# A change to a kernel

A Trainium2 kernel in raw Bass. Each change is traced through the code before it is run; then its result is given, and at the end why.

## The inputs

From the reference program:

~~~python
kernel_name = 'mk_xattn_ffn_d1_seqx_r8_581a45'
~~~

The reference program's inputs, by name, type and shape:

~~~text
x: float32 [16, 128, 256]
ctx_2048: float32 [16, 128, 256]
L0_xattn_theta_w: float32 [64, 128]
L0_xattn_theta_b: float32 [64]
L0_xattn_phi_w: float32 [64, 128]
L0_xattn_phi_b: float32 [64]
L0_xattn_g_w: float32 [64, 128]
L0_xattn_g_b: float32 [64]
L0_xattn_ln_gamma: float32 [64, 256]
L0_xattn_ln_beta: float32 [64, 256]
L0_xattn_out_w: float32 [128, 64]
L0_xattn_out_b: float32 [128]
L0_ffn_Wg: float32 [16, 256]
L0_ffn_W1: float32 [16, 176, 256]
L0_ffn_W3: float32 [16, 176, 256]
L0_ffn_W2: float32 [16, 256, 176]
L0_ffn_Ws1: float32 [352, 256]
L0_ffn_Ws3: float32 [352, 256]
L0_ffn_Ws2: float32 [256, 352]
~~~

## The kernel

This version passes the check below. Parts that the changes do not touch are left out, as marked.

~~~python
from contextlib import ExitStack
import numpy as np
import concourse.bass as bass
from concourse import mybir
ALU = mybir.AluOpType
ACT = mybir.ActivationFunctionType
AX = mybir.AxisListType
F32 = mybir.dt.float32
F16 = mybir.dt.float16
I32 = mybir.dt.int32
U32 = mybir.dt.uint32
P = 128
B = 16
T = 256
L = 64
NE = 16
NU = NE + 2
NF = 176
FC = NF // 2
NG = 4
TOPG = 2
TOPK = 4
EPS = 1e-5
# ... lines 24 to 45 stand in the diff
        def sem(name):
            return stack.enter_context(nc.semaphore(name))
        def span(at, n):
            return slice(at, at + n) if isinstance(at, int) else bass.ds(at, n)
        def wait(eng, s, n):
            if not isinstance(n, int) or n > 0:
                eng.wait_ge(s, n)
        def own_wait(eng):
            eng.nop(nofuse=True)
        par = sb("par", [P, NCOLS])
        hal = sb("hal", [P, 3 * P], F16)
        ident16, tri16, ones16 = hal[:, 0:P], hal[:, P:2 * P], hal[:, 2 * P:3 * P]
        def c(name, rows=P):
            a, b = COLS[name]
# ... lines 60 to 69 stand in the diff
        st1 = sb("st1", [P, B, 6])
        mv1 = sb("mv1", [P, B, 2])
        r1 = sb("r1", [P, B])
        xn = sb("xn", [P, 2, T])
        th = sb("th", [L, 2, T])
        ph = sb("ph", [L, 2, T])
        g_sb = sb("g_sb", [P, 2, 2 * L])
# ... lines 77 to 95 left out
        xn2 = sb("xn2", [P, 2, T])
        Q = 4
# ... lines 98 to 103 left out
        score = sb("score", [P, Q * NE])
# ... lines 105 to 108 left out
        gsel = sb("gsel", [P, Q * NG])
        gsub = sb("gsub", [P, Q * NG])
        masked = sb("masked", [P, Q * NE])
        top8 = sb("top8", [P, Q * 8])
        repl = sb("repl", [P, Q * NE])
        sel = sb("sel", [P, Q * NE])
# ... lines 115 to 130 stand in the diff
        nt_i = sb("nt_i", [P, NE], I32)
        nt_s = sb("nt_s", [P, NE], I32)
        nt_f = sb("nt_f", [P, NE])
        ntc = sb("ntc", [P, NE])
        te = sb("te", [1, NT])
        tst0 = sb("tst0", [1, NT])
# ... lines 137 to 142 stand in the diff
        hh = sb("hh", [P, 2, 2 * NF], F16)
# ... lines 144 to 154 stand in the diff
        par_in, ctx_in_s, wst_in0, wst_in1 = sem("par_in"), sem("ctx_loaded"), sem("wst_in0"), sem("wst_in1")
        x_in = [sem(f"x_in{i}") for i in range(4)]
        wst_in = [wst_in0, wst_in1]
        names = ("stat_done aggr_done r1_eps r1_done wg_hi wg_lo base_set xn_ready xc_ready tp_mm thph_ready g_mm g_ready s_mm max_ready "
                 "p_ready pt_mm pt_ready rs_ready t_mm tx_ready ts_done ta_done tmv_ready st_mm gmv_done vneg_ready "
# ... lines 160 to 173 stand in the diff
        def pipeline(eng, step):
            for s in range(FIRST):
                step(s, s)
            with eng.Fori(FIRST, LAST - 3, 4) as i:
                for v in range(4):
                    step(i + v, v)
            for s in range(LAST, STEPS):
                step(s, s % 4)
        def does(s, lag):
# ... lines 183 to 196 stand in the diff
            for u in range(2):
                step(0, u)
            with eng.Fori(1, B) as b:
                for u in range(2):
                    step(b, u)
# ... lines 202 to 205 left out
        U, H, Y = [TP, GP], [SP_, PT], [TS, HO]
        X16 = [b.bitcast(F16)[:, 0:4 * P] for b in (XB, LB)]
        H16 = [h.bitcast(F16)[0:FC, 0:4 * P] for h in H]
        block = stack.enter_context(nc.Block())
        @block.sync
        def _(sp):
# ... lines 212 to 217 left out
            for n in range(4):
                sp.dma_start(x3[:, 4 * n:4 * n + 4, :], xv[:, 4 * n:4 * n + 4, :]).then_inc(x_in[n], 16)
            sp.dma_start(c3, cv).then_inc(ctx_in_s, 16)
            def load_weights(e, j):
                wait(sp, S["wl_ready"], e - 1)
                sp.dma_start(wst13[:, j, :], w13_in[span(e, 1), :, :].rearrange("a p f -> (a p) f")).then_inc(wst_in[j], 16)
                sp.dma_start(wst2[:, j, :], w2_in[span(e, 1), :, :].rearrange("a p f -> (a p) f")).then_inc(wst_in[j], 16)
            for e in range(2):
                load_weights(e, e)
            with sp.Fori(2, NU - 1, 2) as e:
# ... lines 228 to 254 stand in the diff
            act.wait_ge(par_in, 32)
# ... lines 256 to 263 stand in the diff
                A(th[:, j, :], TP[0:L, 0:T], ACT.Identity, bias=c("thb", L))
                A(ph[:, j, :], TP[0:L, T:2 * T], ACT.Identity, bias=c("phb", L)).then_inc(S["thph_ready"], 1)
            def exps(b, j):
                act.wait_ge(S["max_ready"], b + 1)
                wait(act, S["pt_mm"], b - 1)
                wait(act, S["rs_ready"], b - 1)
# ... lines 270 to 273 left out
            def copy_pT(b, j):
                act.wait_ge(S["pt_mm"], b + 1)
                wait(act, S["t_mm"], b - 1)
                A(pT[:, j, :], PT, ACT.Copy).then_inc(S["pt_ready"], 1)
            def relu(b, j):
                act.wait_ge(S["ht_mm"], b + 1)
                wait(act, S["o_mm"], b - 1)
# ... lines 281 to 287 stand in the diff
                if does(s, 2):
                    high(s - 2, v % 2)
                if does(s, 0):
                    exps(s, v % 2)
                if does(s, 1):
                    relu(s - 1, (v + 1) % 2)
                if does(s, 0):
                    copy_pT(s, v % 2)
                weights_high(s, v)
                if routes(s, v):
                    act.wait_ge(S["route_z"], s - 1)
                    A(qe[:, :], qz[:, :], ACT.Exp).then_inc(S["route_e"], 4)
# ... lines 300 to 306 stand in the diff
                wait(act, G["ht_mm"], n - 1)
                A(hh[:, j, 0:NF], hid[:, j, :], ACT.Copy).then_inc(G["hhi_ready"], 1)
            def sstep(b, u):
                n = 2 * b + u
                if shared(n, 0):
# ... lines 312 to 326 stand in the diff
        @block.tensor
        def _(pe):
            mm, tr = nc.tensor.matmul, nc.tensor.transpose
            ident = c("ident")
            pe.wait_ge(par_in, 32)
            pe.wait_ge(ctx_in_s, 16)
            def project(b, j):
                wait(pe, S["thph_ready"], b)
                mm(TP[0:L, 0:T], c("thw"), ctx_all[:, span(b * T, T)], start=True, stop=True)
                pe.wait_ge(S["xn_ready"], b + 1)
                mm(TP[0:L, T:2 * T], c("phw"), xn[:, j, :], start=True, stop=True).then_inc(S["tp_mm"], 1)
                wait(pe, S["g_ready"], b)
# ... lines 339 to 363 left out
            def mean_all(b, j):
                pe.wait_ge(S["tmv_ready"], b + 1)
                mm(TS[:, 2 * L:2 * L + 2], c("mean"), tmv[:, j, :], start=True, stop=True).then_inc(S["st_mm"], 1)
            def transpose_h(b, j):
                pe.wait_ge(S["hpre_ready"], b + 1)
                wait(pe, S["xr_ready"], b)
                own_wait(pe)
                for h in range(2):
                    i = tr(HO[0:L, h * P:(h + 1) * P], hpre[:, j, h * L:(h + 1) * L], ident)
                i.then_inc(S["ht_mm"], 1)
            def project_out(b, j):
                pe.wait_ge(S["hr_ready"], b + 1)
                mm(HO[:, T:2 * T], c("outw", L), hr[:, j, :], start=True, stop=True).then_inc(S["o_mm"], 1)
            def transpose_rows(b):
# ... lines 378 to 384 stand in the diff
                wait(pe, S["lg_ready"], b)
                if u == 0 and (not isinstance(b, int) or b > 0):
                    pe.wait_ge(S["pre_read"], b)
                for k in range(4):
                    for w in range(2):
                        i = mm(LB[:, u * NE:(u + 1) * NE], xT_all[:, span((b * 4 + k) * P, P)],
# ... lines 391 to 402 left out
            def step(s, v):
                j, k = v % 2, (v + 1) % 2
                if does(s, 0):
                    project(s, j)
                if does(s, 1):
                    attend(s - 1, k)
                if does(s, 2):
                    transpose_rows(s - 2)
                if does(s, 0):
                    scores(s, j)
                if does(s, 1):
                    mean_all(s - 1, k)
                if does(s, 2):
                    if not isinstance(s, int) or s == 2:
                        pe.wait_ge(S["wg_lo"], 1)
                    router(s - 2, (v + 2) % 4)
                if does(s, 1):
                    transpose_h(s - 1, k)
                if does(s, 0):
                    transpose_p(s, j)
                if does(s, 1):
                    project_out(s - 1, k)
# ... lines 425 to 453 stand in the diff
            def sstep(b, u):
# ... lines 455 to 493 stand in the diff
                    dve.wait_ge(x_in[b // 4], 16)
                V.bn_stats(st1[:, b, :], x_all[:, b * T:(b + 1) * T]).then_inc(S["stat_done"], 1)
            for b in range(B):
# ... lines 497 to 503 stand in the diff
            V.scalar_tensor_tensor(wg16[:, :, NE:2 * NE], c("wg").rearrange("p (k e) -> p k e", e=NE), WS,
                                   wg16[:, :, 0:NE], ALU.mult, ALU.subtract).then_inc(S["wg_lo"], 1)
            dve.wait_ge(S["r1_done"], 1)
            def normalise(b, j):
                wait(dve, S["g_mm"], b - 1)
                V.tensor_scalar(xn[:, j, :], x_all[:, span(b * T, T)], mv1[:, span(b, 1), 0:1].rearrange("p a c -> p (a c)"),
                                r1[:, span(b, 1)], ALU.subtract, ALU.mult).then_inc(S["xn_ready"], 1)
            def values(b, j):
                dve.wait_ge(S["g_mm"], b + 1)
                wait(dve, S["t_mm"], b - 1)
                V.tensor_tensor(g_sb[:, j, :], GP[:, 0:2 * L], c("gb"), ALU.add).then_inc(S["g_ready"], 1)
            def row_max(b, j):
                dve.wait_ge(S["s_mm"], b + 1)
                wait(dve, S["p_ready"], b - 1)
# ... lines 518 to 540 left out
                V.scalar_tensor_tensor(hc[:, j, :], tx[:, j, :], gmv[:, j, 0:1], c("gamma"), ALU.subtract, ALU.mult).then_inc(S["hc_done"], 1)
# ... lines 542 to 545 left out
                V.scalar_tensor_tensor(hpre[:, j, :], hc[:, j, :], trs[:, j:j + 1], c("beta"), ALU.mult, ALU.add).then_inc(S["hpre_ready"], 1)
            def residual(b, j):
                dve.wait_ge(S["o_mm"], b + 1)
                dve.wait_ge(S["xc_ready"], b + 1)
                xs = x_all[:, span(b * T, T)]
                V.scalar_tensor_tensor(xs, HO[:, T:2 * T], c("outb"), xs, ALU.add, ALU.add).then_inc(S["xr_ready"], 1)
            def stats2(b, j):
                dve.wait_ge(S["xr_ready"], b + 1)
                own_wait(dve)
                V.bn_stats(st2[:, j, :], x_all[:, span(b * T, T)]).then_inc(S["st2_done"], 1)
                dve.wait_ge(S["st2_done"], b + 1)
                wait(dve, S["r2_ready"], b - 1)
                own_wait(dve)
                V.bn_aggr(mv2[:, j, :], st2[:, j, :]).then_inc(S["mv2_ready"], 1)
            def normalise2(b, j):
                dve.wait_ge(S["r2_ready"], b + 1)
                wait(dve, S["hi_ready"], b - 1)
                V.tensor_scalar(xn2[:, j, :], x_all[:, span(b * T, T)], mv2[:, j, 0:1], r2[:, j:j + 1],
# ... lines 564 to 570 stand in the diff
                V.tensor_copy(xT_all[:, span(b * 4 * P, 4 * P)], XB16).then_inc(S["xt_ready"], 1)
            def logits(b, u):
                dve.wait_ge(S["l_mm"], b + 1)
                V.tensor_scalar(lg[:, u * NE:(u + 1) * NE], LB[:, u * NE:(u + 1) * NE], 1 / WS, None, ALU.mult).then_inc(S["lg_ready"], 1)
# ... lines 575 to 584 stand in the diff
                def after(n):
                    dve.wait_ge(S["route_v"], r0 + n)
                def bc(a, n):
                    return a.unsqueeze(2).broadcast_to([P, a.shape[1], n])
                lg3, z3, e3, sc3, m3 = (rows3(a, NE) for a in (lg, qz, qe, score, masked))
                dve.wait_ge(S["lg_ready"], s - 1)
                V.tensor_reduce(qm[:, :], lg3, AX.X, ALU.max).then_inc(S["route_v"], 1)
                after(1)
                V.tensor_tensor(z3, lg3, bc(qm[:, :], NE), ALU.subtract).then_inc(S["route_z"], 4)
                dve.wait_ge(S["route_e"], s - 1)
                V.tensor_reduce(qs[:, :], e3, AX.X, ALU.add).then_inc(S["route_v"], 1)
                after(2)
                V.reciprocal(qr[:, :], qs[:, :]).then_inc(S["route_v"], 1)
                after(3)
                V.tensor_tensor(sc3, e3, bc(qr[:, :], NE), ALU.mult).then_inc(S["route_v"], 1)
                after(4)
                V.tensor_reduce(gmax[:, :], rows3(score, NG), AX.X, ALU.max).then_inc(S["route_v"], 1)
# ... lines 602 to 608 left out
                V.tensor_tensor(e4, other, own, ALU.is_equal).then_inc(S["route_v"], 1)
# ... lines 610 to 613 left out
                V.tensor_tensor(gcmp[:, :], gcmp[:, :], geq[:, :], ALU.add).then_inc(S["route_v"], 1)
                after(8)
                V.tensor_reduce(grank[:, :], gcmp[:, :].rearrange("p (g h) -> p g h", h=NG), AX.X, ALU.add).then_inc(S["route_v"], 1)
                after(9)
                V.tensor_scalar(gsel[:, :], grank[:, :], float(TOPG), None, ALU.is_lt)
                V.tensor_scalar(gsub[:, :], grank[:, :], float(TOPG), -1.0, ALU.is_lt, ALU.add).then_inc(S["route_v"], 1)
                after(10)
                mg, sg = rows3(masked, NG), rows3(score, NG)
                V.tensor_tensor(mg, sg, bc(gsel[:, :], NG), ALU.mult).then_inc(S["route_v"], 1)
                after(11)
                V.tensor_tensor(mg, mg, bc(gsub[:, :], NG), ALU.add).then_inc(S["route_v"], 1)
# ... lines 625 to 637 left out
                V.tensor_tensor(sel[:, :], masked[:, :], repl[:, :], ALU.subtract).then_inc(S["route_v"], 1)
                after(16)
                V.tensor_scalar(sel16[:, :], sel[:, :], 2.0, None, ALU.is_ge).then_inc(S["sel_ready"], 4)
                V.tensor_scalar(sel[:, :], sel[:, :], 2.0, None, ALU.is_ge).then_inc(S["route_v"], 1)
                after(17)
                V.tensor_tensor_scan(cum[:, :], c("carry"), sel[:, :], 0.0, ALU.mult, ALU.add).then_inc(S["route_v"], 1)
                after(18)
                V.tensor_tensor(cum[:, :], cum[:, :], sel[:, :], ALU.mult).then_inc(S["route_v"], 1)
                after(19)
                k4 = onek[:, :].rearrange("p (q k e) -> p q k e", q=Q, k=TOPK)
                v4 = onev[:, :].rearrange("p (q k e) -> p q k e", q=Q, k=TOPK)
                by_k = lambda a: rows3(a, NE).unsqueeze(2).broadcast_to([P, Q, TOPK, NE])
# ... lines 650 to 659 stand in the diff
                after(23)
                V.tensor_tensor(base[:, :], base[:, :], LB[:, 128:128 + NE], ALU.add).then_inc(S["pre_read"], 4)
                V.tensor_tensor(v4, k4, by_k(slot), ALU.mult).then_inc(S["route_v"], 1)
                after(24)
                V.tensor_reduce(slot_f[:, span(col, Q * TOPK)], onev[:, :].rearrange("p (q e) -> p q e", e=NE), AX.X, ALU.add).then_inc(S["route_v"], 4)
                after(RV)
                V.tensor_copy(slot_k[:, span(col, Q * TOPK)], slot_f[:, span(col, Q * TOPK)]).then_inc(S["slot_ready"], 4)
            def step(s, v):
                j, k = v % 2, (v + 1) % 2
                if does(s, 0):
                    normalise(s, j)
                if does(s, 2):
                    normalise2(s - 2, j)
                if does(s, 1):
                    latent(s - 1, k)
                if does(s, 0):
                    values(s, j)
                if does(s, 2):
                    low(s - 2, j)
                if does(s, 0):
                    row_max(s, j)
                if does(s, 1):
                    latent_norm(s - 1, k)
                if does(s, 2):
                    copy_xT(s - 2)
                if does(s, 1):
                    latent_out(s - 1, k)
                weights_low(s, v)
                if does(s, 2):
                    logits(s - 2, (v + 2) % 4)
                if does(s, 1):
                    residual(s - 1, k)
                    stats2(s - 1, k)
                if routes(s, v):
                    route(s)
            pipeline(dve, step)
            tv = [0]
            def link(i):
                tv[0] += 1
                i.then_inc(S["table_v"], 1)
                dve.wait_ge(S["table_v"], tv[0])
            dve.wait_ge(S["pre_read"], B)
            link(V.tensor_tensor(cnt[:, :], base[:, :], c("base"), ALU.subtract))
            V.tensor_copy(cnt_i[:, :], cnt[:, :]).then_inc(S["counts_ready"], 1)
# ... lines 704 to 711 left out
            ends = ntc[0:1, :].unsqueeze(1).broadcast_to([1, NT, NE])
            link(V.tensor_tensor(i3, ends, c("tau", 1).unsqueeze(2).broadcast_to([1, NT, NE]), ALU.is_le))
            link(V.tensor_reduce(te[:, :], i3, AX.X, ALU.add))
            link(V.tensor_tensor(c3, i3, ends, ALU.mult))
# ... lines 716 to 785 stand in the diff
            pool.wait_ge(par_in, 32)
            pool.wait_ge(S["aggr_done"], B)
            G.tensor_scalar(r1[:, :], mv1[:, :, 1:2].rearrange("p b c -> p (b c)"), EPS, None, ALU.add).then_inc(S["r1_eps"], 1)
            pool.wait_ge(S["r1_eps"], 1)
            G.tensor_tensor(r1[:, :], r1[:, :], c("half"), ALU.pow).then_inc(S["r1_done"], 1)
            pool.wait_ge(ctx_in_s, 16)
            half = c("half")[:, 0:1]
            for s in range(STEPS + 1):
                if does(s, 0):
                    b = s
                    pool.wait_ge(S["xn_ready"], b + 1)
                    xs = x_all[:, b * T:(b + 1) * T]
                    G.tensor_tensor(xs, xs, ctx_all[:, b * T:(b + 1) * T], ALU.add).then_inc(S["xc_ready"], 1)
                if does(s, 1):
# ... lines 800 to 802 left out
                    wait(pool, S["hpre_ready"], b - 1)
                    G.tensor_scalar(vpos[:, j:j + 1], vneg[:, j:j + 1], -1.0, EPS, ALU.mult, ALU.add).then_inc(S["v_done"], 1)
                    pool.wait_ge(S["v_done"], b + 1)
                    G.tensor_tensor(trs[:, j:j + 1], vpos[:, j:j + 1], half, ALU.pow).then_inc(S["trs_ready"], 1)
                    pool.wait_ge(S["mv2_ready"], b + 1)
                    wait(pool, S["xn2_ready"], b - 1)
                    G.tensor_scalar(v2[:, j:j + 1], mv2[:, j, 1:2], EPS, None, ALU.add).then_inc(S["v2_done"], 1)
                    pool.wait_ge(S["v2_done"], b + 1)
                    G.tensor_tensor(r2[:, j:j + 1], v2[:, j:j + 1], half, ALU.pow).then_inc(S["r2_ready"], 1)
                if s >= 6:
                    b = s - 6
                    if b % 4 == 0:
# ... lines 815 to 842 stand in the diff
    g = np.arange(NG)
    return {
        "ident": np.eye(P, dtype=np.float32),
        "mean": np.full((P, P), 1.0 / P, np.float32),
        "lower": tile(g[None, :] < g[:, None]),
# ... lines 848 to 853 stand in the diff
def kernel(x, ctx_2048, L0_xattn_theta_w, L0_xattn_theta_b, L0_xattn_phi_w, L0_xattn_phi_b, L0_xattn_g_w,
           L0_xattn_g_b, L0_xattn_ln_gamma, L0_xattn_ln_beta, L0_xattn_out_w, L0_xattn_out_b, L0_ffn_Wg,
           L0_ffn_W1, L0_ffn_W3, L0_ffn_W2, L0_ffn_Ws1, L0_ffn_Ws3, L0_ffn_Ws2):
    import concourse.bacc as bacc
    from concourse.bass_utils import run_bass_kernel_spmd
    f = lambda a: np.asarray(a)
# ... lines 860 to 865 left out
    consts.update({
        "gamma": latent(L0_xattn_ln_gamma), "beta": latent(L0_xattn_ln_beta),
        "gb": np.broadcast_to(np.tile(f(L0_xattn_g_b), 2), (P, 2 * L)),
# ... lines 869 to 877 left out
    w2 = np.concatenate([f(L0_ffn_W2), f(L0_ffn_Ws2).reshape(T, 2, NF).transpose(1, 0, 2)])
    w13 = np.concatenate([w1, w3], 1).transpose(0, 2, 1).reshape(NU, 2, P, UP1).transpose(0, 2, 1, 3).reshape(NU, P, 2 * UP1)
    w2 = w2.transpose(0, 2, 1).reshape(NU, 2, FC, T).transpose(0, 2, 1, 3).reshape(NU, FC, 2 * T)
# ... lines 881 to 889 left out
~~~

## The check

Each version is built for the chip and then run in the instruction-level simulator with its race detector on. The run must end, and the outputs must be finite and agree with the reference within bounds. A version can fail by a data race, a semaphore race, a deadlock, NaN or inf, wrong values, a read of memory that it has not written, or a refusal by the build. The simulator fills memory that was never written with NaN and refuses most reads of bytes that still belong to an earlier tile. The race detector takes semaphore waits and drains, with what follows from them, as order. Queue order serves between TensorE's matmuls and transposes, except in the row-tile case below; on another engine it does not order a compute instruction's write after an earlier compute instruction's read, whatever the distance. It also counts as data races, when nothing orders them, two engines on one PSUM bank and 32-partition quadrant, reads included; two matmuls from different row tiles of one tiling mode into one bank and quadrant; and two Pool instructions in which different Q7 cores both read or both write the same 16 partitions, the cores being counted from each operand's start partition. A wait on an engine's compute instruction covers its earlier compute instructions. Most reads of SBUF or PSUM bytes last written under another tensor's name are refused, padding included.

## Change 1, to the kernel above

~~~diff
--- before.py
+++ after.py
@@ -24,22 +24,26 @@
 WS = 64.0
 REGION = B * P + P
 NT = (B * P * TOPK + NE * (P - 1)) // P + 1
-NT += NT % 2
+NT += -NT % 4
 SLOTS = NE * REGION
 UP1 = 2 * NF
 W13 = 2 * 2 * UP1
 W2 = 2 * 2 * T
+WU = W13 + W2
+ROW32 = T + NE + 1
+ROW = 2 * ROW32
+TOKENS = B * P
 COLS = {}
 _at = 0
 for _n, _w in (("ident", P), ("mean", P), ("lower", NG * NG), ("rank", TOPK * NE), ("carry", 4 * NE),
-               ("base", NE), ("tau", NT), ("half", NE), ("gamma", 2 * L), ("beta", 2 * L), ("gb", 2 * L),
+               ("base", NE), ("token", B), ("pad", 1), ("tau", NT), ("half", NE), ("gamma", 2 * L), ("beta", 2 * L), ("gb", 2 * L),
                ("thw", L), ("phw", L), ("gw", L), ("wg", 2 * NE), ("outw", P), ("outb", 1), ("thb", 1), ("phb", 1)):
     COLS[_n] = (_at, _at + _w)
     _at += _w
 NCOLS = _at
 def build(nc, x, ctx_in, params, halves, w13_in, w2_in, out):
-    scatter_rows = nc.dram_tensor("slot_rows", (SLOTS, 2 * T), F16, kind="Internal").ap()
-    slot_y = nc.dram_tensor("slot_y", (NT * P, T), F32, kind="Internal").ap()
+    scatter_rows = nc.dram_tensor("slot_rows", (SLOTS + P, ROW), F16, kind="Internal").ap()
+    sums = [nc.dram_tensor(f"sums{j}", (TOKENS + P, T), F32, kind="Internal").ap() for j in range(2)]
     with ExitStack() as stack:
         def sb(name, shape, dt=F32):
             return stack.enter_context(nc.sbuf_tensor(name, shape, dt))
@@ -60,10 +64,9 @@
             return par[0:rows, a:b]
         x_all = sb("x_all", [P, B * T])
         ctx_all = sb("ctx_all", [P, B * T])
-        rows_all = sb("rows_all", [P, B * 2 * T], F16)
+        rows_all = sb("rows_all", [P, B * ROW], F16)
         xT_all = sb("xT_all", [P, B * 4 * P], F16)
-        w13 = sb("w13", [P, NU * W13], F16)
-        w2 = sb("w2", [FC, NU * W2], F16)
+        w = sb("w", [P, NU * WU], F16)
         wst13 = sb("wst13", [P, 2, 2 * UP1])
         wst2 = sb("wst2", [FC, 2, 2 * T])
         wg16 = sb("wg16", [P, 2, 2 * NE], F16)
@@ -115,16 +118,13 @@
         sel16 = sb("sel16", [P, Q * NE], F16)
         cum = sb("cum", [P, Q * NE])
         base = sb("base", [P, NE])
+        pad_rows = sb("pad_rows", [P, ROW32])
+        zero_sum = sb("zero_sum", [P, T])
         slot = sb("slot", [P, Q * NE])
         onek = sb("onek", [P, Q * TOPK * NE])
         onev = sb("onev", [P, Q * TOPK * NE])
         slot_f = sb("slot_f", [P, B * TOPK])
-        slot_c = sb("slot_c", [P, B * TOPK])
-        yslot_k = sb("yslot_k", [P, B * TOPK], U32)
         slot_k = sb("slot_k", [P, B * TOPK], U32)
-        wt_k = sb("wt_k", [P, B * TOPK])
-        zeros16 = sb("zeros16", [P, 2 * T], F16)
-        shift = sb("shift", [P, NE])
         cnt = sb("cnt", [P, NE])
         cnt_i = sb("cnt_i", [P, NE], I32)
         nt_a = sb("nt_a", [P, NE])
@@ -137,6 +137,7 @@
         trow = sb("trow", [1, NT])
         tval = sb("tval", [1, NT])
         row_i = sb("row_i", [1, NT], I32)
+        exp_e = sb("exp_e", [1, NT], I32)
         exp_i = sb("exp_i", [1, NT], I32)
         silu = sb("silu", [P, 2, NF])
         hid = sb("hid", [P, 2, NF])
@@ -144,11 +145,21 @@
         hT = sb("hT", [FC, 2, 4 * P], F16)
         m = NT * NE
         ind, indc = ctx_all[0:1, 0:m], ctx_all[0:1, m:2 * m]
-        xg = ctx_all[:, 2 * m:2 * m + 2 * T].bitcast(F16).rearrange("p (j c) -> p j c", j=2)
-        xT = ctx_all[:, 2 * m + 2 * T:2 * m + 4 * T].bitcast(F16).rearrange("p (j c) -> p j c", j=2)
-        y_sb = ctx_all[:, 2 * m + 4 * T:2 * m + 6 * T].rearrange("p (j c) -> p j c", j=2)
         RING = 4
-        yg = ctx_all[:, :].rearrange("p (r k t) -> p r k t", r=RING, k=TOPK)
+        META = NE + 1
+        _at = [0]
+        def reuse(n):
+            _at[0] += n
+            assert _at[0] <= B * T
+            return ctx_all[:, _at[0] - n:_at[0]]
+        meta = reuse(NT * META)
+        xg32 = reuse(RING * ROW32)
+        xg = xg32.bitcast(F16).rearrange("p (j c) -> p j c", j=RING)
+        xg32 = xg32.rearrange("p (j c) -> p j c", j=RING)
+        xT = reuse(2 * 2 * P).bitcast(F16).rearrange("p (j c) -> p j c", j=2)
+        y_sb = reuse(2 * T).rearrange("p (j c) -> p j c", j=2)
+        part = xT_all[:, :].bitcast(F32).rearrange("p (j b t) -> p j b t", j=2, t=T)
+        idx = sb("idx", [P, 2], U32)
         bank = [stack.enter_context(nc.psum_tensor(f"bank{i}", [P, 512], F32)) for i in range(8)]
         TP, GP, SP_, PT, TS, HO, XB, LB = [b[:, :] for b in bank]
         XB16 = XB.bitcast(F16)[:, 0:4 * P]
@@ -160,14 +171,20 @@
                  "v_done trs_ready hc_done hpre_ready ht_mm hr_ready o_mm xr_ready st2_done mv2_ready v2_done "
                  "r2_ready xn2_ready hi_ready lo_ready xt_mm xt_ready l_mm lg_ready wh_ready wl_ready "
                  "route_z route_e route_v sel_ready pre_mm pre_read slot_ready scattered zero_set counts_ready "
-                 "table_v yslot_ready table_ready tails_in gathered_all out_written acc_v").split()
+                 "table_v table_ready tails_in gathered_all out_written acc_v sums_zero meta_set idx_set hidden_used").split()
         S = {n: sem(n) for n in names}
-        gath = [sem(f"gathered{i}") for i in range(RING)]
+        part_in = [sem(f"part_in{n}") for n in range(2)]
         acc_done = sem("acc_done")
         FFN = "xt_mm xt_ready up_mm silu_ready h_ready hhi_ready hlo_ready ht_mm hT_ready dn_mm y_ready".split()
         SH = {n: sem(f"sh_{n}") for n in FFN}
         EX = {n: sem(f"ex_{n}") for n in FFN}
-        xg_in = [sem("xg_in0"), sem("xg_in1")]
+        LAG = {"xg_in": 0, "xt_ready": 1, "hlo_ready": 2, "hT_ready": 3}
+        RS = {n: [sem(f"ex_{n}{m}") for m in range(RING)] for n in LAG}
+        def ring_count(name, t, rel=None):
+            if isinstance(t, int):
+                return 16 * (t // RING + 1) + (16 if t % RING >= RING - LAG[name] else 0)
+            m = rel % RING
+            return 4 * (t - m) + 16 + (16 if m >= RING - LAG[name] else 0)
         y_out = [sem("y_out0"), sem("y_out1")]
         FIRST, LAST = 4, 16
         STEPS = B + 2
@@ -183,14 +200,15 @@
             return not isinstance(s, int) or 0 <= s - lag < B
         def routes(s, v):
             return v == 1 and (not isinstance(s, int) or s >= 5)
-        def expert_pipeline(eng, step):
-            for s in range(4):
-                step(s, s % 2)
-            with eng.Fori(4, NT - 1, 2) as i:
-                for v in range(2):
-                    step(i + v, v)
-            for s in range(NT, NT + 3):
-                step(s, s % 2)
+        def expert_pipeline(eng, step, lags=3):
+            for s in range(RING):
+                step(s, s, None)
+            with eng.Fori(RING, NT - RING + 1, RING) as i:
+                r = eng.snap(4 * i + 16)
+                for v in range(RING):
+                    step(i + v, v, r)
+            for s in range(NT, NT + lags):
+                step(s, s % RING, None)
         def has(s, lag):
             return not isinstance(s, int) or 0 <= s - lag < NT
         def shared_pipeline(eng, step):
@@ -228,27 +246,42 @@
                 load_weights(e, 0)
                 load_weights(e + 1, 1)
             sp.wait_ge(S["zero_set"], 1)
+            for j in range(2):
+                sp.dma_start(sums[j].rearrange("(b p) t -> p b t", p=P),
+                             zero_sum[:, :].unsqueeze(1).broadcast_to([P, B + 1, T])).then_inc(S["sums_zero"], 16)
+            sp.dma_start(scatter_rows[SLOTS:SLOTS + P, :], pad_rows[:, :].bitcast(F16)).then_inc(S["tails_in"], 16)
             sp.wait_ge(S["counts_ready"], 1)
             with sp.Fori(0, NE) as e:
-                n = sp.value_load(cnt_i[0:1, span(e, 1)], min_val=0, max_val=B * P)
-                sp.dma_start(scatter_rows[bass.ds(e * REGION + n, P), :], zeros16[:, :]).then_inc(S["tails_in"], 16)
-            sp.wait_ge(S["tails_in"], 16 * NE)
+                n = sp.value_load(cnt_i[0:1, span(e, 1)], min_val=0, max_val=TOKENS)
+                sp.dma_start(scatter_rows[bass.ds(e * REGION + n, P), :], pad_rows[:, :].bitcast(F16)).then_inc(S["tails_in"], 16)
+            sp.wait_ge(S["tails_in"], 16 * (NE + 1))
             sp.wait_ge(S["scattered"], 16 * B * TOPK)
             sp.wait_ge(S["table_ready"], 1)
-            def load_tile(t, j):
-                wait(sp, EX["xt_mm"], t - 1)
-                r = sp.value_load(row_i[0:1, span(t, 1)], min_val=0, max_val=SLOTS - P)
-                sp.dma_start(xg[:, j, :], scatter_rows[bass.ds(r, P), :]).then_inc(xg_in[j], 16)
-            for t in range(2):
+            def load_tile(t, v):
+                if not isinstance(t, int) or t >= RING:
+                    sp.wait_ge(RS["xt_ready"][v], ring_count("xt_ready", t - RING, v))
+                r = sp.value_load(row_i[0:1, span(t, 1)], min_val=0, max_val=SLOTS)
+                sp.dma_start(xg[:, v, :], scatter_rows[bass.ds(r, P), :]).then_inc(RS["xg_in"][v], 16)
+            for t in range(RING):
                 load_tile(t, t)
-            with sp.Fori(2, NT - 1, 2) as t:
-                load_tile(t, 0)
-                load_tile(t + 1, 1)
-            ov = out.rearrange("b p t -> (b p) t")
-            with sp.Fori(0, B) as b:
-                sp.wait_ge(acc_done, b + 1)
-                sp.dma_start(ov[bass.ds(b * P, P), :], x_all[:, span(b * T, T)]).then_inc(S["out_written"], 16)
-            sp.wait_ge(S["out_written"], 16 * B)
+            with sp.Fori(RING, NT - RING + 1, RING) as t:
+                for v in range(RING):
+                    load_tile(t + v, v)
+            for j in range(2):
+                sp.wait_ge(y_out[j], 8 * NT)
+            sv = [a[0:TOKENS, :].rearrange("(b p) t -> p b t", p=P) for a in sums]
+            ov = out.rearrange("b p t -> p b t")
+            CB = 4
+            for n in range(B // CB):
+                for j in range(2):
+                    if n >= 2:
+                        sp.wait_ge(acc_done, n - 1)
+                    sp.dma_start(part[:, j, CB * (n % 2):CB * (n % 2) + CB, :], sv[j][:, CB * n:CB * n + CB, :]).then_inc(part_in[n % 2], 16)
+            for n in range(B // CB):
+                sp.wait_ge(acc_done, n + 1)
+                sp.dma_start(ov[:, CB * n:CB * n + CB, :],
+                             x_all[:, CB * n * T:CB * (n + 1) * T].rearrange("p (b t) -> p b t", t=T)).then_inc(S["out_written"], 16)
+            sp.wait_ge(S["out_written"], 16 * B // CB)
         @block.scalar
         def _(act):
             A = nc.scalar.activation
@@ -256,8 +289,8 @@
             def weights_high(s, v):
                 j = v % 2
                 act.wait_ge(wst_in[j], 16 * s + 32 - 16 * j)
-                A(w13[:, span(s * W13, 2 * UP1)], wst13[:, j, :], ACT.Copy, scale=WS)
-                A(w2[:, span(s * W2, 2 * T)], wst2[:, j, :], ACT.Copy, scale=WS).then_inc(S["wh_ready"], 1)
+                A(w[:, span(s * WU, 2 * UP1)], wst13[:, j, :], ACT.Copy, scale=WS)
+                A(w[0:FC, span(s * WU + W13, 2 * T)], wst2[:, j, :], ACT.Copy, scale=WS).then_inc(S["wh_ready"], 1)
             def theta_phi(b, j):
                 act.wait_ge(S["tp_mm"], b + 1)
                 wait(act, S["s_mm"], b - 1)
@@ -281,7 +314,7 @@
                 A(hr[:, j, :], HO[0:L, 0:T], ACT.Relu).then_inc(S["hr_ready"], 1)
             def high(b, j):
                 act.wait_ge(S["xn2_ready"], b + 1)
-                A(rows_all[:, span(b * 2 * T, T)], xn2[:, j, :], ACT.Copy).then_inc(S["hi_ready"], 1)
+                A(rows_all[:, span(b * ROW, T)], xn2[:, j, :], ACT.Copy).then_inc(S["hi_ready"], 1)
             def step(s, v):
                 if does(s, 0):
                     theta_phi(s, v % 2)
@@ -300,7 +333,6 @@
             pipeline(act, step)
             def gate(G, n, j):
                 act.wait_ge(G["up_mm"], n + 1)
-                wait(act, G["h_ready"], n - 1)
                 A(silu[:, j, :], U[j][:, 0:NF], ACT.Silu, scale=1 / WS).then_inc(G["silu_ready"], 1)
             def hidden_high(G, n, j):
                 act.wait_ge(G["h_ready"], n + 1)
@@ -312,15 +344,16 @@
                     gate(SH, n, u)
                     hidden_high(SH, n, u)
             shared_pipeline(act, sstep)
-            def estep(s, v):
+            def estep(s, v, r):
                 k = (v + 1) % 2
                 if has(s, 1):
                     gate(EX, s - 1, k)
                 if has(s, 3):
                     t = s - 3
+                    e = act.value_load(exp_e[0:1, span(t, 1)], min_val=0, max_val=NE - 1)
                     act.wait_ge(EX["dn_mm"], t + 1)
                     wait(act, y_out[k], 8 * (t - k))
-                    A(y_sb[:, k, :], Y[k][:, 0:T], ACT.Copy, scale=1 / WS).then_inc(EX["y_ready"], 1)
+                    A(y_sb[:, k, :], Y[k][:, 0:T], ACT.Copy, scale=meta[:, span(t * META + e, 1)]).then_inc(EX["y_ready"], 1)
                 if has(s, 1):
                     hidden_high(EX, s - 1, k)
             expert_pipeline(act, estep)
@@ -378,7 +411,7 @@
                 pe.wait_ge(S["lo_ready"], b + 1)
                 wait(pe, S["xt_ready"], b)
                 for k in range(4):
-                    i = tr(XB16[:, k * P:(k + 1) * P], rows_all[:, span(b * 2 * T + k * P, P)], ident16)
+                    i = tr(XB16[:, k * P:(k + 1) * P], rows_all[:, span(b * ROW + k * P, P)], ident16)
                 i.then_inc(S["xt_mm"], 1)
             def router(b, u):
                 pe.wait_ge(S["xt_ready"], b + 1)
@@ -425,29 +458,23 @@
                 if routes(s, v):
                     count(s)
             pipeline(pe, step)
-            def up(G, n, j, xt, wcol):
-                first = True
-                for part, wpart in ((0, 0), (0, 1), (1, 0)):
-                    for k in range(2):
-                        i = mm(U[j][:, 0:UP1], xt(2 * part + k), w13[:, span(wcol + (2 * wpart + k) * UP1, UP1)],
-                               start=first, stop=part == 1 and k == 1)
-                        first = False
-                i.then_inc(G["up_mm"], 1)
-            def transpose_hidden(G, n, j):
-                pe.wait_ge(G["hlo_ready"], n + 1)
-                wait(pe, G["hT_ready"], n - 1)
+            def up(done, j, xt, wcol):
+                for k in range(2):
+                    for wpart, part in ((0, 0), (0, 1), (1, 0)):
+                        i = mm(U[j][:, 0:UP1], xt(2 * part + k), w[:, span(wcol + (2 * wpart + k) * UP1, UP1)],
+                               start=k == 0 and (wpart, part) == (0, 0), stop=k == 1 and wpart == 1)
+                i.then_inc(done, 1)
+            def transpose_hidden(done, j):
                 for k in range(4):
                     i = tr(H16[j][:, k * P:(k + 1) * P], hh[:, j, k * FC:(k + 1) * FC], ident16)
-                i.then_inc(G["ht_mm"], 1)
-            def down(G, n, j, y, wcol, start, stop):
-                pe.wait_ge(G["hT_ready"], n + 1)
-                first = start
-                for part, wpart in ((0, 0), (0, 1), (1, 0)):
-                    for k in range(2):
+                i.then_inc(done, 1)
+            def down(done, j, y, wcol, start, stop):
+                for k in range(2):
+                    for wpart, part in ((0, 0), (0, 1), (1, 0)):
                         i = mm(y[:, 0:T], hT[:, j, (2 * part + k) * P:(2 * part + k + 1) * P],
-                               w2[:, span(wcol + (2 * wpart + k) * T, T)], start=first, stop=stop and part == 1 and k == 1)
-                        first = False
-                i.then_inc(G["dn_mm"], 1)
+                               w[0:FC, span(wcol + W13 + (2 * wpart + k) * T, T)],
+                               start=start and k == 0 and (wpart, part) == (0, 0), stop=stop and k == 1 and wpart == 1)
+                i.then_inc(done, 1)
             pe.wait_ge(S["wl_ready"], NU)
             for n in ("thph_ready", "g_ready", "p_ready", "pt_ready", "gmv_done", "xr_ready", "xt_ready", "pre_read"):
                 pe.wait_ge(S[n], B)
@@ -455,39 +482,45 @@
                 n = 2 * b + u
                 if shared(n, 0):
                     wait(pe, SH["h_ready"], n - 1)
-                    up(SH, n, u, lambda k: xT_all[:, span((b * 4 + k) * P, P)], (NE + u) * W13)
+                    up(SH["up_mm"], u, lambda k: xT_all[:, span((b * 4 + k) * P, P)], (NE + u) * WU)
                 if shared(n, 1):
-                    transpose_hidden(SH, n - 1, 1 - u)
+                    pe.wait_ge(SH["hlo_ready"], n)
+                    wait(pe, SH["hT_ready"], n - 2)
+                    transpose_hidden(SH["ht_mm"], 1 - u)
                 if shared(n, 2):
                     if u == 0:
                         wait(pe, SH["y_ready"], b - 1)
-                    down(SH, n - 2, u, Y[0], (NE + u) * W2, start=u == 0, stop=u == 1)
+                    pe.wait_ge(SH["hT_ready"], n - 1)
+                    down(SH["dn_mm"], u, Y[0], (NE + u) * WU, start=u == 0, stop=u == 1)
             shared_pipeline(pe, sstep)
             pe.wait_ge(S["table_ready"], 1)
             pe.wait_ge(SH["y_ready"], B)
-            def estep(s, v):
+            def estep(s, v, r):
                 k = (v + 1) % 2
+                def ready(name, lag):
+                    t = s - lag
+                    pe.wait_ge(RS[name][(v - lag) % RING], ring_count(name, t) if r is None else r)
+                if has(s, 3):
+                    e = pe.value_load(exp_i[0:1, span(s - 3, 1)], min_val=0, max_val=(NE - 1) * WU)
+                    ready("hT_ready", 3)
+                    down(EX["dn_mm"], k, Y[k], e, start=True, stop=True)
                 if has(s, 0):
-                    pe.wait_ge(xg_in[v], 8 * (s - v) + 16)
-                    wait(pe, EX["xt_ready"], s - 1)
+                    ready("xg_in", 0)
                     for q in range(4):
-                        i = tr(X16[v][:, q * P:(q + 1) * P], xg[:, v, q * P:(q + 1) * P], ident16)
+                        i = tr(X16[v % 2][:, q * P:(q + 1) * P], xg[:, v, q * P:(q + 1) * P], ident16)
                     i.then_inc(EX["xt_mm"], 1)
                 if has(s, 1):
-                    e = pe.value_load(exp_i[0:1, span(s - 1, 1)], min_val=0, max_val=NE - 1)
-                    pe.wait_ge(EX["xt_ready"], s)
-                    wait(pe, EX["h_ready"], s - 2)
-                    up(EX, s - 1, k, lambda q: xT[:, k, q * P:(q + 1) * P], e * W13)
+                    e = pe.value_load(exp_i[0:1, span(s - 1, 1)], min_val=0, max_val=(NE - 1) * WU)
+                    ready("xt_ready", 1)
+                    up(EX["up_mm"], k, lambda q: xT[:, k, q * P:(q + 1) * P], e)
                 if has(s, 2):
-                    transpose_hidden(EX, s - 2, v)
-                if has(s, 3):
-                    e = pe.value_load(exp_i[0:1, span(s - 3, 1)], min_val=0, max_val=NE - 1)
-                    wait(pe, EX["y_ready"], s - 4)
-                    down(EX, s - 3, k, Y[k], e * W2, start=True, stop=True)
+                    ready("hlo_ready", 2)
+                    transpose_hidden(EX["ht_mm"], v % 2)
             expert_pipeline(pe, estep)
         @block.vector
         def _(dve):
             V = nc.vector
+            rows32 = rows_all[:, :].bitcast(F32).rearrange("p (b c) -> p b c", c=ROW32)
             rows3 = lambda a, n: a[:, :].rearrange("p (q e) -> p q e", e=n)
             for b in range(B):
                 if b % 4 == 0:
@@ -497,7 +530,14 @@
                 dve.wait_ge(S["stat_done"], b + 1)
                 V.bn_aggr(mv1[:, b, :], st1[:, b, :]).then_inc(S["aggr_done"], 1)
             dve.wait_ge(par_in, 32)
-            V.memset(zeros16[:, :], 0.0).then_inc(S["zero_set"], 1)
+            for name, lag in LAG.items():
+                for m in range(RING - lag, RING):
+                    dve.sem_inc(RS[name][m], 16)
+            V.memset(pad_rows[:, :], 0.0).then_inc(S["meta_set"], 1)
+            V.memset(zero_sum[:, :], 0.0)
+            V.tensor_copy(rows32[:, :, ROW32 - 1:ROW32].bitcast(U32), c("token").unsqueeze(2))
+            dve.wait_ge(S["meta_set"], 1)
+            V.tensor_copy(pad_rows[:, ROW32 - 1:ROW32].bitcast(U32), c("pad")).then_inc(S["zero_set"], 1)
             V.tensor_scalar(wg16[:, :, 0:NE], c("wg").rearrange("p (k e) -> p k e", e=NE), WS, None, ALU.mult).then_inc(S["wg_hi"], 1)
             V.tensor_copy(base[:, :], c("base")).then_inc(S["base_set"], 1)
             dve.wait_ge(S["wg_hi"], 1)
@@ -564,7 +604,7 @@
                                 ALU.subtract, ALU.mult).then_inc(S["xn2_ready"], 1)
             def low(b, j):
                 dve.wait_ge(S["hi_ready"], b + 1)
-                V.tensor_tensor(rows_all[:, span(b * 2 * T + T, T)], xn2[:, j, :], rows_all[:, span(b * 2 * T, T)],
+                V.tensor_tensor(rows_all[:, span(b * ROW + T, T)], xn2[:, j, :], rows_all[:, span(b * ROW, T)],
                                 ALU.subtract).then_inc(S["lo_ready"], 1)
             def copy_xT(b):
                 dve.wait_ge(S["xt_mm"], b + 1)
@@ -575,10 +615,10 @@
             def weights_low(s, v):
                 j = v % 2
                 dve.wait_ge(S["wh_ready"], s + 1)
-                V.scalar_tensor_tensor(w13[:, span(s * W13 + 2 * UP1, 2 * UP1)], wst13[:, j, :], WS,
-                                       w13[:, span(s * W13, 2 * UP1)], ALU.mult, ALU.subtract)
-                V.scalar_tensor_tensor(w2[:, span(s * W2 + 2 * T, 2 * T)], wst2[:, j, :], WS,
-                                       w2[:, span(s * W2, 2 * T)], ALU.mult, ALU.subtract).then_inc(S["wl_ready"], 1)
+                V.scalar_tensor_tensor(w[:, span(s * WU + 2 * UP1, 2 * UP1)], wst13[:, j, :], WS,
+                                       w[:, span(s * WU, 2 * UP1)], ALU.mult, ALU.subtract)
+                V.scalar_tensor_tensor(w[0:FC, span(s * WU + W13 + 2 * T, 2 * T)], wst2[:, j, :], WS,
+                                       w[0:FC, span(s * WU + W13, 2 * T)], ALU.mult, ALU.subtract).then_inc(S["wl_ready"], 1)
             RV = 28
             def route(s):
                 r0 = (s - 5) * (RV // 4)
@@ -650,10 +690,8 @@
                 V.tensor_tensor(k4, by_k(cum), c("rank").rearrange("p (k e) -> p k e", k=TOPK).unsqueeze(1).broadcast_to([P, Q, TOPK, NE]),
                                 ALU.is_equal).then_inc(S["route_v"], 1)
                 after(20)
-                V.tensor_tensor(v4, k4, by_k(score), ALU.mult).then_inc(S["route_v"], 1)
-                after(21)
+                V.tensor_tensor(rows32[:, span(s - 5, Q), T:T + NE], sc3, rows3(sel, NE), ALU.mult).then_inc(S["route_v"], 2)
                 col = (s - 5) * TOPK
-                V.tensor_reduce(wt_k[:, span(col, Q * TOPK)], onev[:, :].rearrange("p (q e) -> p q e", e=NE), AX.X, ALU.add).then_inc(S["route_v"], 1)
                 dve.wait_ge(S["pre_mm"], s - 1)
                 V.tensor_tensor(rows3(slot, NE), LB[:, 64:64 + Q * NE].rearrange("p (q e) -> p q e", e=NE),
                                 base[:, :].unsqueeze(1).broadcast_to([P, Q, NE]), ALU.add).then_inc(S["route_v"], 1)
@@ -716,70 +754,58 @@
             link(V.tensor_reduce(tst0[:, :], c3, AX.X, ALU.max))
             link(V.tensor_tensor(trow[:, :], c("tau", 1), tst0[:, :], ALU.subtract))
             link(V.tensor_scalar(trow[:, :], trow[:, :], float(P), None, ALU.mult))
-            link(V.scalar_tensor_tensor(trow[:, :], te[:, :], float(REGION), trow[:, :], ALU.mult, ALU.add))
             link(V.tensor_scalar(tval[:, :], te[:, :], float(NE), None, ALU.is_lt))
             link(V.tensor_tensor(trow[:, :], trow[:, :], tval[:, :], ALU.mult))
+            link(V.scalar_tensor_tensor(trow[:, :], te[:, :], float(REGION), trow[:, :], ALU.mult, ALU.add))
             link(V.tensor_tensor(te[:, :], te[:, :], tval[:, :], ALU.mult))
             link(V.tensor_copy(row_i[:, :], trow[:, :]))
-            V.tensor_copy(exp_i[:, :], te[:, :]).then_inc(S["table_ready"], 1)
-            link(V.memset(shift[:, :], 0.0))
-            link(V.tensor_scalar(shift[:, 1:NE], nt_f[:, 0:NE - 1], float(P), float(-REGION), ALU.mult, ALU.add))
-            s3 = ctx_all[:, 0:B * TOPK * NE].rearrange("p (s e) -> p s e", e=NE)
-            link(V.tensor_tensor(s3, slot_f[:, :].unsqueeze(2).broadcast_to([P, B * TOPK, NE]),
-                                 c("base").unsqueeze(1).broadcast_to([P, B * TOPK, NE]), ALU.is_ge))
-            link(V.tensor_tensor(s3, s3, shift[:, :].unsqueeze(1).broadcast_to([P, B * TOPK, NE]), ALU.mult))
-            link(V.tensor_reduce(slot_c[:, :], s3, AX.X, ALU.add))
-            link(V.tensor_tensor(slot_c[:, :], slot_c[:, :], slot_f[:, :], ALU.add))
-            V.tensor_copy(yslot_k[:, :], slot_c[:, :]).then_inc(S["yslot_ready"], 1)
+            V.tensor_copy(exp_e[:, :], te[:, :])
+            V.tensor_scalar(exp_i[:, :], te[:, :], float(WU), None, ALU.mult).then_inc(S["table_ready"], 1)
             def hidden(G, n, j):
                 dve.wait_ge(G["silu_ready"], n + 1)
-                wait(dve, G["hlo_ready"], n - 1)
                 V.scalar_tensor_tensor(hid[:, j, :], U[j][:, NF:UP1], 1 / WS, silu[:, j, :], ALU.mult, ALU.mult).then_inc(G["h_ready"], 1)
-            def hidden_low(G, n, j):
+            def hidden_low(G, n, j, done, by):
                 dve.wait_ge(G["hhi_ready"], n + 1)
-                V.tensor_tensor(hh[:, j, NF:2 * NF], hid[:, j, :], hh[:, j, 0:NF], ALU.subtract).then_inc(G["hlo_ready"], 1)
-            def copy_hT(G, n, j):
+                V.tensor_tensor(hh[:, j, NF:2 * NF], hid[:, j, :], hh[:, j, 0:NF], ALU.subtract).then_inc(done, by)
+            def copy_hT(G, n, j, done, by):
                 dve.wait_ge(G["ht_mm"], n + 1)
                 wait(dve, G["dn_mm"], n - 1)
-                V.tensor_copy(hT[:, j, :], H16[j]).then_inc(G["hT_ready"], 1)
+                V.tensor_copy(hT[:, j, :], H16[j]).then_inc(done, by)
             def sstep(b, u):
                 n = 2 * b + u
                 if shared(n, 0):
                     hidden(SH, n, u)
                 if shared(n, 1):
-                    copy_hT(SH, n - 1, 1 - u)
+                    copy_hT(SH, n - 1, 1 - u, SH["hT_ready"], 1)
                 if shared(n, 0):
-                    hidden_low(SH, n, u)
+                    hidden_low(SH, n, u, SH["hlo_ready"], 1)
                 if u == 1 and shared(n, 2):
                     dve.wait_ge(SH["dn_mm"], n - 1)
                     xs = x_all[:, span((b - 1) * T, T)]
                     V.scalar_tensor_tensor(xs, Y[0][:, 0:T], 1 / WS, xs, ALU.mult, ALU.add).then_inc(SH["y_ready"], 1)
             shared_pipeline(dve, sstep)
-            def estep(s, v):
+            def estep(s, v, r):
                 k = (v + 1) % 2
                 if has(s, 0):
                     dve.wait_ge(EX["xt_mm"], s + 1)
+                    V.tensor_copy(meta[:, span(s * META, META)], xg32[:, v, T:ROW32])
                     wait(dve, EX["up_mm"], s - 1)
-                    V.tensor_copy(xT[:, v, :], X16[v]).then_inc(EX["xt_ready"], 1)
+                    V.tensor_copy(xT[:, v % 2, :], X16[v % 2]).then_inc(RS["xt_ready"][v], 16)
                 if has(s, 1):
                     hidden(EX, s - 1, k)
                 if has(s, 2):
-                    copy_hT(EX, s - 2, v)
+                    copy_hT(EX, s - 2, v % 2, RS["hT_ready"][(v - 2) % RING], 16)
                 if has(s, 1):
-                    hidden_low(EX, s - 1, k)
+                    hidden_low(EX, s - 1, k, RS["hlo_ready"][(v - 1) % RING], 16)
             expert_pipeline(dve, estep)
-            with dve.Fori(0, B - RING + 1, RING) as i:
-                for r in range(RING):
-                    b = i + r
-                    dve.wait_ge(gath[r], 16 * TOPK + i * (16 * TOPK // RING))
-                    xs = x_all[:, span(b * T, T)]
-                    for k in range(TOPK):
-                        n = V.scalar_tensor_tensor(xs, yg[:, r, k, :], wt_k[:, span(b * TOPK + k, 1)], xs, ALU.mult, ALU.add)
-                        if k < TOPK - 1:
-                            n.then_inc(S["acc_v"], 1)
-                            dve.wait_ge(S["acc_v"], b * (TOPK - 1) + k + 1)
-                        else:
-                            n.then_inc(acc_done, 1)
+            CB = 4
+            for n in range(B // CB):
+                dve.wait_ge(part_in[n % 2], 32 * (n // 2 + 1))
+                xs = x_all[:, CB * n * T:CB * (n + 1) * T]
+                pj = [part[:, j, CB * (n % 2):CB * (n % 2) + CB, :].rearrange("p b t -> p (b t)") for j in range(2)]
+                V.scalar_tensor_tensor(xs, pj[0], 1 / WS, xs, ALU.mult, ALU.add).then_inc(S["acc_v"], 1)
+                dve.wait_ge(S["acc_v"], n + 1)
+                V.scalar_tensor_tensor(xs, pj[1], 1 / WS, xs, ALU.mult, ALU.add).then_inc(acc_done, 1)
         @block.gpsimd
         def _(pool):
             G = nc.gpsimd
@@ -815,28 +841,24 @@
                         pool.wait_ge(S["slot_ready"], b + 4)
                     for k in range(TOPK):
                         G.indirect_dma_start(scatter_rows, bass.IndirectOffsetOnAxis(ap=slot_k[:, b * TOPK + k:b * TOPK + k + 1], axis=0),
-                                             rows_all[:, b * 2 * T:(b + 1) * 2 * T], None).then_inc(S["scattered"], 16)
+                                             rows_all[:, b * ROW:(b + 1) * ROW], None).then_inc(S["scattered"], 16)
             for b in range(STEPS + 1 - 6, B):
                 if b % 4 == 0:
                     pool.wait_ge(S["slot_ready"], b + 4)
                 for k in range(TOPK):
                     G.indirect_dma_start(scatter_rows, bass.IndirectOffsetOnAxis(ap=slot_k[:, b * TOPK + k:b * TOPK + k + 1], axis=0),
-                                         rows_all[:, b * 2 * T:(b + 1) * 2 * T], None).then_inc(S["scattered"], 16)
-            def write_tile(t, j):
+                                         rows_all[:, b * ROW:(b + 1) * ROW], None).then_inc(S["scattered"], 16)
+            pool.wait_ge(S["sums_zero"], 32)
+            def add_tile(t, j):
                 pool.wait_ge(EX["y_ready"], t + 1)
-                pool.dma_start(slot_y[span(t * P, P), :], y_sb[:, j, :]).then_inc(y_out[j], 16)
+                wait(pool, y_out[j], 8 * (t - j))
+                G.tensor_copy(idx[:, j:j + 1], meta[:, span(t * META + NE, 1)].bitcast(U32)).then_inc(S["idx_set"], 1)
+                pool.wait_ge(S["idx_set"], t + 1)
+                G.indirect_dma_start(sums[j], bass.IndirectOffsetOnAxis(ap=idx[:, j:j + 1], axis=0),
+                                     y_sb[:, j, :], None, compute_op=ALU.add).then_inc(y_out[j], 16)
             with pool.Fori(0, NT - 1, 2) as t:
-                write_tile(t, 0)
-                write_tile(t + 1, 1)
-            for j in range(2):
-                pool.wait_ge(y_out[j], 8 * NT)
-            pool.wait_ge(S["yslot_ready"], 1)
-            for b in range(B):
-                r = b % RING
-                wait(pool, acc_done, b - RING + 1)
-                for k in range(TOPK):
-                    G.indirect_dma_start(yg[:, r, k, :], None, slot_y,
-                                         bass.IndirectOffsetOnAxis(ap=yslot_k[:, b * TOPK + k:b * TOPK + k + 1], axis=0)).then_inc(gath[r], 16)
+                add_tile(t, 0)
+                add_tile(t + 1, 1)
 def constants():
     k = np.arange(P)
     tile = lambda a: np.broadcast_to(np.asarray(a, np.float32).reshape(1, -1), (P, np.asarray(a).size))
@@ -848,6 +870,8 @@
         "rank": tile(np.repeat(np.arange(1, TOPK + 1), NE)),
         "carry": tile(np.tile(np.arange(NE) > 0, 4)),
         "base": tile(np.arange(NE) * REGION),
+        "token": (k[:, None] + P * np.arange(B)[None, :]).astype(np.float32),
+        "pad": (TOKENS + k[:, None]).astype(np.float32),
         "tau": tile(np.arange(NT)),
         "half": np.full((P, NE), -0.5, np.float32),
     }, np.concatenate([np.eye(P), k[:, None] < k[None, :], np.ones((P, P))], 1).astype(np.float16)
~~~

### Trace

1. Hunks in order.
- Constants: NT rounding, WU, ROW32, ROW, TOKENS, columns `token` and `pad`; DRAM `scatter_rows` widened by P rows, and `sums[0..1]` replaces `slot_y`.
- SBUF: `rows_all` widened, `w13`/`w2` merged into `w`; `pad_rows`, `zero_sum`, `exp_e`, `idx` added; five buffers dropped; `ctx_all` carved anew, `part` laid over `xT_all`.
- Semaphores: RS rings with preloads, `part_in`, `sums_zero`, `meta_set`, `idx_set`; `expert_pipeline` unrolled by 4.
- sync: zeroing, pads, ring loads, final loads and stores.
- scalar: `gate` loses a wait, `y_sb` scale comes from `meta`.
- tensor: new order in `estep`, several waits removed.
- vector: `sem_inc`, token/pad copies, routing weights, tables, ring increments, final sum.
- gpsimd: accumulating scatter.

2. Sizes. (8192+2032)//128+1 = 80, so `-NT % 4` adds 0. WU = 1408+1024 = 2432, and `w` takes 18·2432·2 = 87552 bytes, the same as the two old buffers. Other growth: rows 1088, pads 1092, zeros 1024, `exp_e` 320, `idx` 8, `par` 68, less 1856: under 2 KiB net. The total cannot be formed. The carve is meta 0:1360, xg 1360:2452, xT 2452:2964, y_sb 2964:3476, below 4096. `part` needs 2·8·256 = 4096 f32, exactly `xT_all`.

3. Ring counts. Can a loop wait use one `r` for all lags? At base i, v ≥ lag gives t//4 = i/4 with no preload, needing 4i+16. For v < lag, t//4 = i/4−1, slot m ≥ 4−lag, preload 16: again 4i+16. xt_ready tile 3 waits 32 = preload 16 + 16. Tail, t=79: 16·20+16 = 336, supplied. `load_tile` at t0=4, v=3: argument 3, 4·0+16+16 = 32, tile 3's copy. The preloads and later increments all come from the vector queue in order, and each wait needs their full sum, so no alternative increment meets it.

4. Loops: head 0..3, Fori 4..76 by 4, tail 80..82. Parity k=(v+1)%2 equals that of s−1 and s−3. Correct.

5. Removed waits, expert tiles.
- `down(t)` over Y[t%2], read by the scalar copy of t−2: hT_ready(t) ← ht_mm(t) ← hlo(t) ← hhi(t), and scalar step t+1 issues copy t−2 before `hidden_high(t)`. Covered.
- Transposes of s over X16[s%2]: tensor step s−1 already waited `ready("xt_ready", 1)` for s−2.
- `up(t)` over U: xt_ready(t) follows `hidden(t-2)` on the vector engine, which itself waited for the gate.
- `transpose_hidden(t)` over H16: hlo(t) comes in vector step t+1, after `copy_hT(t-2)` in step t.

6. `hidden` lost its hlo wait. Vector queue order does not protect the write of `hid[j]` after `hidden_low(n-2)` reads it. Experts: silu(n) ← up_mm(n), and the tensor queue waited hlo(n−2) in step n before `up(n)` in step n+1. Shared: step n−1 waits `SH["hlo_ready"]` ≥ n−1 before `up(n)`. `gate` losing h_ready: the shared `up` keeps `wait(pe, SH["h_ready"], n - 1)`, and the expert case follows from step 5. Shared-to-expert handover: the tensor engine waits y_ready B, and the vector queue had issued all earlier reads before that. All closed.

7. Cycle check at step s: down(s−3) needs vector step s−1; up(s−1) needs its copy in vector step s−1; transpose_hidden(s−2) needs hlo from vector step s−1; the scalar copy needs down at the head of tensor step s. Pool's wait on y_out concerns tile t−2. Every edge points backward or follows engine order.

8. Matmul groups: order (0,0),(0,1),(1,0) within k; start only on the first, stop only on k=1, wpart=1. Three products per k are kept. `down` contracts 88 partitions with `w[0:FC]`, which both weight writers fill.

9. Tables. An unused tile has te=16: the masked offset is 0, then te·REGION = 34816 = SLOTS, whose pad rows are written. te is then masked to 0. `exp_i` ≤ 15·2432 = 36480. `exp_e` precedes the `table_ready` instruction; scalar reaches its value_load after up_mm waits, which follow table_ready on the tensor engine.

10. Row metadata. rows32 columns T..T+15 get score·sel after(20), when sel is 0/1 (stage 17). The increment of 2 replaces two of 1, so slot gives 23 and RV stays 28. `slot_ready` is later on the same engine, covering the scatter's read. Token is column 272, written early and disjoint from the hi/lo writes. Pads carry TOKENS+k, unique in any tile; tile tails reach at most row n+126, inside the 128 pad rows.

11. Is the token damaged by `V.tensor_copy(meta..., xg32...)`, an fp32 copy of an integer pattern? It is a subnormal of at most 2175. The Trainium skill's page on scalar operands and raw-bit mode calls the fp32 add on bit patterns exact for subnormals, in raw-bit mode only; it does not say that an ordinary copy keeps them, nor that it flushes them. Pool then copies U32 to U32, below 2^24. A flush would send every row to token 0; that is a residual risk.

12. Another question: the scatter and tile loads carry fp32 weights as F16. Low halves can look like f16 NaN. No arithmetic uses them as F16, since the transposes stop at column 512 and `meta` reads fp32. Only a finiteness test on the DMA itself would object, which no printed line shows.

13. Accumulating scatter. The Trainium skill's DMA page makes accumulation SWDGE only, with unique indices, and an earlier accumulate must have completed. `indirect_dma_start` is on Pool; a tile holds one expert's tokens, each once; `wait(pool, y_out[j], 8 * (t - j))` asks 16 per earlier tile of that j, t=79: 624 = 39·16. `sums_zero` 32 covers both zero fills, and `idx` is rewritten only after that wait and read after `idx_set`. `meta` reaches Pool and scalar through xt_ready, up, down, y_ready. `xg` is refilled only after xt_ready, whose instruction follows the `meta` copy.

14. Final sum. sync waits 640 = 40·16 on each y_out. Chunk n≥2 waits acc_done n−1, so its half of `part` is free, and the vector wait for chunk n−2 has passed; part_in asks 32, 32, 64, 64 against two DMAs per chunk. The second add waits `acc_v` n+1. Output waits 64 = 4·16. Scale: Y is 64·y, weight in `meta`, 1/WS at the end. Sum row b·128+p matches token and `ov`. `xT_all`'s last matmul reads precede the expert y_ready.

15. Operands: a [P,1] dynamic scale on a scalar Copy is a per-partition pointer operand that the instruction takes. The parameter assembly for `token` and `pad` is left out.

16. Nothing found fails. The riskiest access is the accumulation into `sums[j]`, closed by `wait(pool, y_out[j], 8 * (t - j))`. What remains is the metadata carried as F16 bytes and as a subnormal. The forecast is a pass.

Verdict before the run: it passes the check (chance of passing: 72 in 100).

### Result

The version produced NaN or inf.

~~~text
NonfiniteError: rows_all has 20 nan elements, 0.02861721611721612%
~~~

## Trying a fix

Step 12 found this fault. The message's `rows_all` is the scatter's source: 20 / 0.0002861721611721612 gives 69888 elements, or P·ROW = 128·546, one block. The NaN are F16 readings of finite fp32 weight halves; every DMA of these rows needs an F32 view.

~~~diff
--- before.py
+++ after.py
@@ -43,5 +43,5 @@
 NCOLS = _at
 def build(nc, x, ctx_in, params, halves, w13_in, w2_in, out):
-    scatter_rows = nc.dram_tensor("slot_rows", (SLOTS + P, ROW), F16, kind="Internal").ap()
+    scatter_rows = nc.dram_tensor("slot_rows", (SLOTS + P, ROW32), F32, kind="Internal").ap()
     sums = [nc.dram_tensor(f"sums{j}", (TOKENS + P, T), F32, kind="Internal").ap() for j in range(2)]
     with ExitStack() as stack:
@@ -250,9 +250,9 @@
                 sp.dma_start(sums[j].rearrange("(b p) t -> p b t", p=P),
                              zero_sum[:, :].unsqueeze(1).broadcast_to([P, B + 1, T])).then_inc(S["sums_zero"], 16)
-            sp.dma_start(scatter_rows[SLOTS:SLOTS + P, :], pad_rows[:, :].bitcast(F16)).then_inc(S["tails_in"], 16)
+            sp.dma_start(scatter_rows[SLOTS:SLOTS + P, :], pad_rows[:, :]).then_inc(S["tails_in"], 16)
             sp.wait_ge(S["counts_ready"], 1)
             with sp.Fori(0, NE) as e:
                 n = sp.value_load(cnt_i[0:1, span(e, 1)], min_val=0, max_val=TOKENS)
-                sp.dma_start(scatter_rows[bass.ds(e * REGION + n, P), :], pad_rows[:, :].bitcast(F16)).then_inc(S["tails_in"], 16)
+                sp.dma_start(scatter_rows[bass.ds(e * REGION + n, P), :], pad_rows[:, :]).then_inc(S["tails_in"], 16)
             sp.wait_ge(S["tails_in"], 16 * (NE + 1))
             sp.wait_ge(S["scattered"], 16 * B * TOPK)
@@ -262,5 +262,5 @@
                     sp.wait_ge(RS["xt_ready"][v], ring_count("xt_ready", t - RING, v))
                 r = sp.value_load(row_i[0:1, span(t, 1)], min_val=0, max_val=SLOTS)
-                sp.dma_start(xg[:, v, :], scatter_rows[bass.ds(r, P), :]).then_inc(RS["xg_in"][v], 16)
+                sp.dma_start(xg32[:, v, :], scatter_rows[bass.ds(r, P), :]).then_inc(RS["xg_in"][v], 16)
             for t in range(RING):
                 load_tile(t, t)
@@ -842,5 +842,5 @@
                     for k in range(TOPK):
                         G.indirect_dma_start(scatter_rows, bass.IndirectOffsetOnAxis(ap=slot_k[:, b * TOPK + k:b * TOPK + k + 1], axis=0),
-                                             rows_all[:, b * ROW:(b + 1) * ROW], None).then_inc(S["scattered"], 16)
+                                             rows_all[:, :].bitcast(F32)[:, b * ROW32:(b + 1) * ROW32], None).then_inc(S["scattered"], 16)
             for b in range(STEPS + 1 - 6, B):
                 if b % 4 == 0:
@@ -848,5 +848,5 @@
                 for k in range(TOPK):
                     G.indirect_dma_start(scatter_rows, bass.IndirectOffsetOnAxis(ap=slot_k[:, b * TOPK + k:b * TOPK + k + 1], axis=0),
-                                         rows_all[:, b * ROW:(b + 1) * ROW], None).then_inc(S["scattered"], 16)
+                                         rows_all[:, :].bitcast(F32)[:, b * ROW32:(b + 1) * ROW32], None).then_inc(S["scattered"], 16)
             pool.wait_ge(S["sums_zero"], 32)
             def add_tile(t, j):
~~~

Weights and the token's subnormal pattern are finite as fp32. A pair of finite F16 values is finite too: an all-ones fp32 exponent would need an all-ones F16 exponent in the upper half. Row bytes, 4·273 = 2·546, and semaphore counts stay. The remaining risks are the token's passage through the fp32 `meta` copy and faults in the accumulating scatter or final sum that this stop hid. A pass is likelier than not. Chance of passing: 80 in 100.

The patched version passed the check.

The pass confirms that an F32 view of the whole path satisfies the check, and that in the simulator the token reaches `idx` intact through the fp32 `meta` copy; the patched version was not run on a chip. The patch moves the same bytes to the same places, so it quiets the check and changes no result. No wait is added and no part of the change is given up. No hunk was tested alone.

## Why change 1 failed

The rule, borne out by the block size in the message and by the pass with an F32 view, is that the simulator tests a DMA source for finiteness in the dtype of the view through which the DMA reads it. Before the change the rows held only the F16 high and low parts. On a chip (not run) the F16 label should leave the weight bytes unchanged: the Trainium skill's DMA page gives the default operation as memcpy, source and destination are both F16, and `meta` reads the bytes back as fp32.

The trace in hindsight. Step 12 went wrong. It said that "Low halves can look like f16 NaN" and then closed with "Only a finiteness test on the DMA itself would object, which no printed line shows." It treated such a test as absent, although the check lists "NaN or inf" as a failure of its own beside "wrong values".

It also did not count. A scatter's block carries 128 × 4 = 512 nonzero weights, and about 1 in 32 patterns of a low half has the F16 exponent all ones, so about 16 bad elements are expected and a clean read is very unlikely. Step 16 named the residue but still forecast a pass.

Step 11's residual concern was not reached by the first run. The patched version keeps the fp32 copy into `meta` and the U32 view in the copy into `idx`, and it passed, so the simulator keeps the subnormal; what a chip does with it is not shown. It also passed with the `idx_set` wait that step 13 took as enough. The sizes, ring counts and `route_v` totals hold. One sentence of step 3 is too wide: the increments of `RS["xg_in"]` come from the tile loads that sync issues, not from the vector queue. That ring has no preload, and tile t is loaded into its slot only after the `xt_ready` wait for tile t−4, so its counts are still safe.

To carry over. When a change packs fp32 or integer bits into a buffer that a DMA moves under another float dtype, such as F16, ask whether the checker tests the moved elements in the dtype of the view through which they are read, and count how many of them would read as NaN or inf. Declaring the transfer in the dtype of the packed values avoids it where the other contents are finite in that view.
